# A change to a kernel

A Trainium2 kernel in raw Bass. Each change is traced through the code before it is run; then its result is given, and at the end why.

## The inputs

From the reference program:

~~~python
kernel_name = 'mk_gnn_preln_d4_gnn_r32_db1a64'
~~~

The reference program's inputs, by name, type and shape:

~~~text
x: float32 [3125, 256]
src: int32 [53125]
dst: int32 [53125]
edge_attr_3: float32 [53125, 3]
edge_type_3: int32 [53125]
edge_weight: float32 [53125]
node_type_4: int32 [3125]
L0_gnn_W: float32 [256, 256]
L0_gnn_b: float32 [256]
L0_gnn_W1: float32 [256, 256]
L0_gnn_b1: float32 [256]
L0_gnn_W2: float32 [256, 256]
L0_gnn_b2: float32 [256]
L1_gnn_W: float32 [256, 256]
L1_gnn_b: float32 [256]
L2_gnn_W_Q: float32 [3, 4, 8, 32, 32]
L2_gnn_W_K: float32 [3, 4, 8, 32, 32]
L2_gnn_W_V: float32 [3, 4, 8, 32, 32]
L2_gnn_W_E: float32 [3, 3, 8, 32, 32]
L2_gnn_mu: float32 [3, 8, 3]
L2_gnn_Wo: float32 [3, 256, 256]
L2_gnn_bo: float32 [3, 256]
L2_gnn_ln1_g: float32 [3, 256]
L2_gnn_ln1_b: float32 [3, 256]
L2_gnn_ln2_g: float32 [3, 256]
L2_gnn_ln2_b: float32 [3, 256]
L2_gnn_w1: float32 [3, 256, 1024]
L2_gnn_b1: float32 [3, 1024]
L2_gnn_w2: float32 [3, 1024, 256]
L2_gnn_b2: float32 [3, 256]
L2_gnn_out_g: float32 [256]
L2_gnn_out_b: float32 [256]
L3_gnn_W: float32 [256, 256]
L3_gnn_a_src: float32 [8, 32]
L3_gnn_a_dst: float32 [8, 32]
L3_gnn_edge_W: float32 [256, 3]
L3_gnn_edge_b: float32 [256]
L3_gnn_bias: float32 [256]
~~~

## The kernel

This version passes the check below. Parts that the changes do not touch are left out, as marked.

~~~python
import concourse.bass as bass
from concourse import mybir
from contextlib import ExitStack
F32 = mybir.dt.float32
I32 = mybir.dt.int32
U8 = mybir.dt.uint8
ALU = mybir.AluOpType
ACT = mybir.ActivationFunctionType
AX = mybir.AxisListType
P = 128
N = 3125
NB = 25
NP = NB * P
D = 256
H = 8
HD = D // H
HC = HD + 1
VC = H * HC
E = 53125
T = 418
# ... lines 21 to 25 left out
KT = 4
GT = 2 * GP
NG = NPR // GP
NT = 2 * NPR
U = 5
WT = 16
WP, WQ, WG = WT // 2, WT // 4, NT // WT
RQ = 10
CH = NT // 4
# ... lines 35 to 39 left out
def wait(eng, sem, value):
    if isinstance(value, int) and value <= 0:
        return
    eng.wait_ge(sem, value)
    if not isinstance(value, int):
        eng.nop(nofuse=True)
def at(tensor, index):
    if isinstance(index, int):
        return tensor[:, index, :]
    return tensor[:, bass.ds(index, 1), :].rearrange("p a b -> p (a b)")
def spread(ap, axis, count):
    shape = list(ap.shape)
    shape.insert(axis, count)
    return ap.unsqueeze(axis).broadcast_to(shape)
def load_blocks(nc, engine, c, first, count):
    _, blocks = nc.values_load_multi_w_load_instructions(
        c.block_i[0:1, bass.ds(first + GP, count)], engines=[engine], min_val=0, max_val=NB - 1,
        skip_runtime_bounds_check_because="the table of blocks holds none above NB - 1")
    return blocks
# ... lines 59 to 71 left out
    def sb(self, name, shape, dt=F32):
        return self.stack.enter_context(self.nc.sbuf_tensor(f"{self.name}_{name}", shape, dt))
# ... lines 74 to 121 left out
        turned = [st.sb(f"turned{s}", [P, 2, P]) for s in range(3)]
        stats = st.sb("stats", [P, NB, 6])
        mean, var, gap, shift = (st.sb(x, [P, NB]) for x in ("mean", "var", "gap", "shift"))
        total = st.ps("total", [P, NB + 1])
        flips = [st.ps(f"flips{s}", [P, 512]) for s in range(2)]
        product = [st.ps(f"product{s}", [P, 512]) for s in range(2)]
        cleared, landed, packed, counted, summed, stored = (
            st.sem(x) for x in ("cleared", "landed", "packed", "counted", "summed", "stored"))
        x_landed, w_landed, done, safe, rooted, shifted, normed, flipped, turned_ready, product_ready, taken = (
            st.sem(x) for x in ("x_landed", "w_landed", "done", "safe", "rooted", "shifted", "normed", "flipped",
                                "turned_ready", "product_ready", "taken"))
# ... lines 133 to 255 left out
def source_degrees(nc, c):
    C, SHARE = 11, 4
    BY_SP, BY_ACT, BY_POOL = range(0, 14), range(14, 22), range(22, NPR // 8)
    LO = 64
    HI = NP // LO
    with Stage(nc, "degrees") as st:
        size, size_i, nothing = st.sb("size", [P, NB]), st.sb("size_i", [P, NB], I32), st.sb("nil", [P, NB])
        offset, step = st.sb("offset", [P, NB + 1]), st.sb("step", [P, NB + 1])
        turn_i, turn = st.sb("turn_i", [CH, 2], I32), st.sb("turn", [CH, 2])
# ... lines 265 to 270 left out
        total = st.sb("total", [HI, 3 * LO])
        full, seen = st.sb("full", [P, NB]), st.sb("seen", [P, NB])
        sums, degree = st.ps("sums", [HI, 512]), st.ps("degree", [P, 512])
        rows = st.ps("rows", [P, 512])
        done, numbered, spread_out, tables_ready, split, marked, hot, used, tallied, joined, safe, rooted = (
            st.sem(x) for x in ("done", "numbered", "spread_out", "tables_ready", "split", "marked", "hot", "used",
                                "tallied", "joined", "safe", "rooted"))
        landed, act_landed, pool_landed, laid, scaled = (
            st.sem(x) for x in ("landed", "act_landed", "pool_landed", "laid", "scaled"))
# ... lines 280 to 397 left out
        ends = st.sb("ends", [P, 2, H])
        key_t, differ = st.sb("key_t", [CH, 4, P]), st.sb("differ", [CH, 4, P])
        origin, tail = st.sb("origin", [CH, 4]), st.sb("tail", [H, NT])
# ... lines 401 to 574 left out
def linear(nc, c, name, source, weights, columns, finish, after=None):
    with Stage(nc, name) as st:
        here, here_ready = [st.sb(f"here{s}", [P, D]) for s in range(2)], st.sem("here_ready")
        turned = [st.sb(f"turned{s}", [P, 2, P]) for s in range(2)]
        flips = [st.ps(f"flips{s}", [P, 2, P]) for s in range(2)]
        product = [st.ps(f"product{s}", [P, columns]) for s in range(2)]
        flipped, turned_ready, product_ready, product_free = (
            st.sem(x) for x in ("flipped", "turned_ready", "product_ready", "product_free"))
# ... lines 583 to 609 left out
            def turn(t, s):
                wait(act, flipped, t + 1)
                if not (isinstance(t, int) and t < 2):
                    wait(act, product_ready, t)
                act.activation(turned[s][:, :, :], flips[s][:, :, :], ACT.Copy).then_inc(turned_ready, 1)
# ... lines 615 to 634 left out
        turned = [st.sb(f"turned{s}", [P, 2, P]) for s in range(2)]
        hidden = [st.sb(f"hidden{s}", [P, chunks, P]) for s in range(2)]
        flips = st.ps("flips", [P, 2, P])
        before = [st.ps(f"before{s}", [P, chunks, P]) for s in range(2)]
        product = [st.ps(f"product{s}", [P, D]) for s in range(2)]
        flipped, turned_ready, before_ready, hidden_ready, product_ready, product_free = (
            st.sem(x) for x in ("flipped", "turned_ready", "before_ready", "hidden_ready", "product_ready",
                                "product_free"))
# ... lines 643 to 680 left out
            def turn(t, s):
                wait(act, flipped, t + 1)
                act.activation(turned[s][:, :, :], flips[:, :, :], ACT.Copy).then_inc(turned_ready, 1)
# ... lines 684 to 701 left out
def spread_sum(nc, c, name):
    ring, hots, wides = 4, 3, 8
    with Stage(nc, name) as st:
        rows = [st.sb(f"rows{s}", [P, 4, D]) for s in range(ring)]
        hot = [st.sb(f"hot{s}", [P, 4, P]) for s in range(hots)]
# ... lines 707 to 709 left out
        hot8 = [st.sb(f"hot8_{s}", [P, 4 * P], U8) for s in range(2)]
        turn8 = [st.sb(f"turn8_{s}", [P, 4 * P], U8) for s in range(2)]
# ... lines 712 to 716 left out
        cleared, lowered, identical, spare, hot_ready, same_ready, repeated, moved, row_ready, counted = (
            st.sem(x) for x in ("cleared", "lowered", "identical", "spare", "hot_ready", "same_ready", "repeated",
                                "moved", "row_ready", "counted"))
        mixed_ready, taken, turned, packed, message_ready, delivered = (
            st.sem(x) for x in ("mixed_ready", "taken", "turned", "packed", "message_ready", "delivered"))
        added = [st.sem(f"added{k}") for k in range(KT)]
# ... lines 723 to 725 left out
        quads = NT // 4
# ... lines 727 to 845 left out
        def _(pe):
# ... lines 847 to 866 left out
            for n in range(quads):
                if n % 4 == 0:
                    blocks = load_blocks(nc, mybir.EngineType.PE, c, 2 * n, 8)
# ... lines 870 to 872 left out
def between_sums(nc, c, name, bias, w1, b1, w2, b2, w):
    CN, held = NB // U, 4
# ... lines 875 to 887 left out
    with Stage(nc, name) as st:
        others = [st.sb(f"other{k}", [P, NB, D])[:, :, :] for k in range(2)]
        parts = [c.h, c.acc[:, :, 0:D]] + others
        turned = [st.sb(f"turned{s}", [P, 2, P]) for s in range(3)]
# ... lines 892 to 898 left out
        before = [st.ps(f"before{s}", [P, 512]) for s in range(2)]
        product = [st.ps(f"product{s}", [P, 512]) for s in range(held)]
        landed = [st.sem(f"landed{g}") for g in range(CN)]
        done, paired, summed, flipped, turned_ready, before_ready, hidden_ready, product_ready, product_free = (
# ... lines 903 to 907 left out
        table = c.rows256.rearrange("(b p) d -> p b d", p=P)
# ... lines 909 to 1086 left out
def gather_sum(nc, c, name, table, target, encode, offset):
    ring, hots_held, held = 8, 3, 3
    with Stage(nc, name) as st:
        rows = [st.sb(f"rows{s}", [P, 4, D]) for s in range(ring)]
        hot = [st.sb(f"hot{s}", [P, 4, P]) for s in range(hots_held)]
        sums = [st.ps(f"sums{s}", [P, 512]) for s in range(held)]
# ... lines 1093 to 1095 left out
        code = [st.sb(f"code{s}", [P, 4, D]) for s in range(2)]
        code_ps = [st.ps(f"code_ps{s}", [P, 2, D]) for s in range(2)]
        landed = [st.sem(f"landed{s}") for s in range(ring)]
        hot_ready, sums_ready, added, cleared, coded, code_ready = (
            st.sem(x) for x in ("hot_ready", "sums_ready", "added", "cleared", "coded", "code_ready"))
# ... lines 1101 to 1114 left out
        def _(dve):
            def mark(n):
                wait(dve, sums_ready, 2 * (n - hots_held + 1))
                dve.tensor_tensor(hot[n % hots_held][:, :, :], spread(c.count[:, :], 1, 4),
                                  spread(c.local[:, 4 * n:4 * n + 4], 2, P), ALU.is_equal).then_inc(hot_ready, 1)
            def add(j, b):
                wait(dve, sums_ready, j + 1)
                if j:
                    wait(dve, added, j)
                else:
                    wait(dve, cleared, 1)
                to = at(target, b)[:, 0:D]
                dve.tensor_tensor(to, to, sums[j % held][:, 0:D], ALU.add).then_inc(added, 1)
            def shift(j):
# ... lines 1129 to 1131 left out
                dve.scalar_tensor_tensor(code[j // 2 % 2][:, j % 2 * 2:j % 2 * 2 + 2, :], code_ps[j % 2][:, :, :],
                                         0.0, spread(offset, 1, 2), ALU.max, ALU.add).then_inc(code_ready, 1)
            for n in range(hots_held):
                mark(n)
            dve.tensor_tensor(place[:, :], c.ident[:, 0:FT], c.ident[:, FT:2 * FT], ALU.add).then_inc(spread_out, 1)
            dve.wait_ge(spread_out, 1)
            dve.tensor_tensor(place[:, :], place[:, :], c.ident[:, 2 * FT:3 * FT], ALU.add).then_inc(spread_out, 1)
            dve.wait_ge(spread_out, 2)
            dve.tensor_tensor(place[:, :], place[:, :], c.ident[:, 3 * FT:4 * FT], ALU.add).then_inc(spread_out, 1)
# ... lines 1141 to 1144 left out
            for n in range(NT // 4):
                if n % 4 == 0:
                    blocks = load_blocks(nc, mybir.EngineType.DVE, c, 2 * n, 8)
# ... lines 1148 to 1154 left out
        def _(pe):
# ... lines 1156 to 1163 left out
            def total(j):
                n = j // 2
                wait(pe, hot_ready, n + 1)
                wait(pe, landed[n % ring], 64 * (n // ring + 1))
                wait(pe, added, j - held + 1)
                for k in range(2):
                    u = j % 2 * 2 + k
                    last = pe.matmul(sums[j % held][:, 0:D], hot[n % hots_held][:, u, :], rows[n % ring][:, u, :],
                                     start=k == 0, stop=k == 1)
                last.then_inc(sums_ready, 1)
            pe.wait_ge(spread_out, 4)
            encoded(0)
            for n in range(NT // 4):
# ... lines 1177 to 1179 left out
                total(2 * n + 1)
        @block.sync
        def _(sp):
# ... lines 1183 to 1191 left out
            for n in range(NT // 4):
                sp.wait_ge(code_ready, 2 * n + 2)
                sp.dma_start(c.code_rows[:, 4 * n:4 * n + 4, :], code[n % 2][:, :, :]).then_inc(code_stored[n % 2], 16)
                if n % (FT // 4) == FT // 4 - 1:
                    load_fields(n // (FT // 4) + 2)
            for s in range(2):
                sp.wait_ge(code_stored[s], 16 * (NT // 8))
def fetch(nc, name, copies):
    with Stage(nc, name) as st:
        landed = st.sem("landed")
        block = st.block()
        @block.sync
        def _(sp):
            for to, source in copies:
                sp.dma_start(to, source).then_inc(landed, 16)
# ... lines 1207 to 1215 stand in the diff
        pens = [st.sb(f"pens{k}", [P, 4, P]) for k in range(2)]
# ... lines 1217 to 1230 stand in the diff
        small = st.ps("small", [P, 512])
        flat_ps, below_ps = small[:, 0:P], small[:, P:2 * P]
        seq_ps = small[0:H, 2 * P:2 * P + 2 * WT]
        tops_ps = small[:, 2 * P + 32:2 * P + 32 + 2 * WT]
        shrink_ps = small[:, 2 * P + 64:2 * P + 64 + H]
        if not typed:
            code = [st.sb(f"code{k}", [P, 4, D]) for k in range(codes)]
            code_landed = [st.sem(f"code_landed{k}") for k in range(codes)]
            summed, joined = st.sem("summed"), st.sem("joined")
        landed = [st.sem(f"landed{s}") for s in range(ring)]
        turn_landed, hot_landed, pens_landed = (
# ... lines 1242 to 1339 stand in the diff
                dve.tensor_tensor_scan(climb[:, :], pens[m % 2][:, 0, :], flat_ps, -FAR, ALU.add, ALU.max
                                       ).then_inc(scanned, 1)
            def scan_down(m):
                wait(dve, scanned, 2 * m + 1)
                dve.tensor_tensor_scan(most[:, ::-1], pens[m % 2][:, 1, ::-1], climb[:, ::-1], -FAR, ALU.add, ALU.max
                                       ).then_inc(scanned, 1)
            def spread_ends(m):
                wait(dve, scanned, 2 * m + 2)
                dve.tensor_tensor(ends[:, :, :], spread(c.each[:, :], 2, 2), spread(most[:, 0::P - 1], 1, WT), ALU.mult
                                  ).then_inc(ends_ready, 1)
            def chain_up(m):
                wait(dve, seq_ready, m + 1)
                start = up[(m - 1) % 2][:, 2 * WT - 1:2 * WT] if m else -FAR
                dve.tensor_tensor_scan(up[m % 2][:, :], c.links[:, m * 2 * WT:(m + 1) * 2 * WT], seq_ps, start,
                                       ALU.add, ALU.max).then_inc(chained, 1)
            def chain_down(m):
                wait(dve, chained, 2 * m + 1)
                links = c.links[:, m * 2 * WT + 1:(m + 1) * 2 * WT + 1]
                dve.tensor_tensor_scan(tops[:, ::-1], links[:, ::-1], up[m % 2][:, ::-1], -FAR, ALU.add, ALU.max
                                       ).then_inc(chained, 1)
            def grow(m):
                if m:
                    start = up[(m - 1) % 2][:, 2 * WT - 1:2 * WT]
                    wait(dve, chained, 2 * m + 2)
                    dve.scalar_tensor_tensor(gap[:, :], tops[:, 0:1], start, start, ALU.max, ALU.subtract
                                             ).then_inc(gap_ready, 1)
            def pick_own(m):
                wait(dve, tops_ready, m + 1)
                dve.tensor_tensor(pick[:, :, :], tops_ps.rearrange("p (u s) -> p s u", s=2), spread(c.each[:, :], 1, 2),
                                  ALU.mult).then_inc(picked, 1)
            def join_own(m):
                wait(dve, picked, 2 * m + 1)
                dve.tensor_reduce(other[:, :], pick[:, :, :], AX.X, ALU.add).then_inc(picked, 1)
            def reach_first(m):
                wait(dve, picked, 2 * m + 2)
                dve.scalar_tensor_tensor(raised[:, :], pens[m % 2][:, 2, :], other[:, 0:1], most[:, :], ALU.add, ALU.max
                                         ).then_inc(reached, 1)
            def reach_last(m):
                wait(dve, reached, 2 * m + 1)
                dve.scalar_tensor_tensor(raised[:, :], pens[m % 2][:, 3, :], other[:, 1:2], raised[:, :], ALU.add,
                                         ALU.max).then_inc(reached, 1)
            def lower(m):
                wait(dve, reached, 2 * m + 2)
                wait(dve, below_ready, m)
                dve.tensor_tensor(zz[:, :], flat_ps, raised[:, :], ALU.subtract).then_inc(zz_ready, 1)
# ... lines 1385 to 1594 stand in the diff
    return w.rearrange("(k p) n -> p k n", p=P)
def row(v, n):
    return v.rearrange("(a n) -> a n", a=1)[:, :].broadcast_to([P, n])
def layer0(nc, c, a):
    with Stage(nc, "L0") as st:
        w1, w2, next_w = (st.sb(x, [P, 2, D]) for x in ("w1", "w2", "next_w"))
        b, b2 = st.sb("b", [P, D]), st.sb("b2", [P, D])
        b1 = st.sb("b1", [P, 2])
        c.blanked = st.sem("blanked")
        with ExitStack() as prep:
            def psb(name, shape, dt=F32):
                return prep.enter_context(nc.sbuf_tensor(name, shape, dt))
            c.ones, c.blank = psb("ones", [P, P]), c.acc.rearrange("p b v -> p (b v)")[:, 0:NB * D]
            c.block, c.raw = psb("block", [P, NPR]), psb("raw", [CH, 2, PAIR, EF])
            c.pack, c.first = psb("pack", [P, T, EF]), psb("first", [P, NB + 1])
            c.start_i, c.before = psb("start_i", [P, NPR], I32), psb("before", [P, NB + 1])
# ... lines 1611 to 1629 left out
def opening(nc, c, a, bias):
    CN = NB // U
    kinds, types = a["L2_gnn_W_E"].shape[1], a["L2_gnn_W_Q"].shape[1]
    parts, lots, ring = 2 + kinds, (range(0, 3), range(3, 6), range(6, H)), 6
    with Stage(nc, "open") as st:
# ... lines 1635 to 1642 left out
        turned = [st.sb(f"turned{s}", [P, 4, P]) for s in range(3)]
# ... lines 1644 to 1652 left out
        pool_split, dve_split, act_split, flipped, turned_ready, draft_ready, values_ready, rows_ready, kept = (
            st.sem(x) for x in ("pool_split", "dve_split", "act_split", "flipped", "turned_ready", "draft_ready",
# ... lines 1655 to 1660 left out
        table = c.kv_rows.rearrange("(y n) w -> n y w", y=kinds)
# ... lines 1662 to 1667 left out
        def _(sp):
            def put(t):
# ... lines 1670 to 1672 left out
                sp.dma_start(table[nodes, :, 0:D], key_rows[s][:, :, :]).then_inc(stored[s], 16)
# ... lines 1674 to 1892 left out
def dense(nc, c, a, l, mask):
# ... lines 1894 to 1913 left out
    with Stage(nc, f"L2d{l}") as st:
        wo, w1, w2 = st.sb("wo", [P, 2, D]), st.sb("w1", [P, 2, 4 * D]), st.sb("w2", [P, 8, D])
        b1, rows = st.sb("b1", [P, 8]), st.sb("rows", [P, 6, D])
        total = st.sb("total", [P, NB * H])
        turned = [st.sb(f"turned{s}", [P, 4, P]) for s in range(3)]
# ... lines 1919 to 1923 left out
        before = [st.ps(f"before{s}", [P, 4, P]) for s in range(2)]
        product = [st.ps(f"product{s}", [P, 512]) for s in range(2)]
        draft = [st.ps(f"draft{s}", [P, 512]) for s in range(2)]
        done, divided, moved, flipped, turned_ready, product_ready, product_free, before_ready, hidden_ready = (
# ... lines 1928 to 1940 left out
        table = c.kv_rows.rearrange("(y n) w -> n y w", y=kinds)
        late = draft + [x[:, :, :].rearrange("p j e -> p (j e)") for x in before] + product
# ... lines 1943 to 1947 left out
        here_ready, draft_ready, values_ready, rows_ready, kept = (
            st.sem(x) for x in ("here_ready", "draft_ready", "values_ready", "rows_ready", "kept"))
# ... lines 1950 to 2291 left out
        b1, rows = st.sb("b1", [P, 8]), st.sb("rows", [P, 10, D])
        wide = st.sb("wide", [P, 2, W])
        total = st.sb("total", [P, NB * H])
        turned = [st.sb(f"turned{s}", [P, 2, P]) for s in range(3)]
# ... lines 2296 to 2300 left out
        scaled, part, tops = st.sb("scaled", [P, U, D]), st.sb("part", [P, 2, D]), st.sb("tops", [P, NB, H])
        flips = [st.ps(f"flips{s}", [P, 512]) for s in range(2)]
        before = [st.ps(f"before{s}", [P, 4, P]) for s in range(2)]
        product = [st.ps(f"product{s}", [P, 512]) for s in range(2)]
        last_ps = [st.ps(f"last_ps{s}", [P, 512]) for s in range(2)]
        done, divided, moved, flipped, turned_ready, product_ready, product_free, before_ready, hidden_ready = (
            st.sem(x) for x in ("done", "divided", "moved", "flipped", "turned_ready", "product_ready",
                                "product_free", "before_ready", "hidden_ready"))
# ... lines 2309 to 2441 left out
            def widen():
                dve.wait_ge(last_landed, 16 * last_copies)
                for k in range(2):
                    then(dve.tensor_tensor(part[:, k, :], wide[:, k, 0:D], rows[:, 8, :], ALU.mult))
                    last = dve.tensor_reduce(wide[:, k, D:W], part[:, k, :].rearrange("p (h d) -> p h d", h=H), AX.X, ALU.add)
                then(last)
                dve.sem_inc(wide_ready, 1)
# ... lines 2449 to 2617 left out
        total = st.sb("total", [P, NB * H])
# ... lines 2619 to 2621 left out
        blocks = out[0:full, :].rearrange("(b p) d -> p b d", p=P)
# ... lines 2623 to 2648 left out
        c.q, c.flat = c.x, c.x[:, :, :].rearrange("p b d -> p (b d)")
# ... lines 2650 to 2656 left out
def program(nc, a, out):
    c = Buffers()
    with ExitStack() as ctx:
        def sb(name, shape, dt=F32):
            return ctx.enter_context(nc.sbuf_tensor(name, shape, dt))
        c.ident, c.count = sb("ident", [P, P]), sb("count", [P, P])
# ... lines 2663 to 2670 left out
        c.each, c.head, c.heads = sb("each", [P, WT]), sb("head", [P, H]), sb("heads", [H, P])
# ... lines 2672 to 2674 left out
        c.sum_rows = [nc.dram_tensor(f"sum_rows{k}", [NP + P, D], F32, kind="Internal").ap() for k in range(KT)]
        c.kv_rows = nc.dram_tensor("kv_rows", [3 * NP, 2 * D], F32, kind="Internal").ap()
        c.feature_rows = nc.dram_tensor("feature_rows", [NP, D + H], F32, kind="Internal").ap()
        c.parked = nc.dram_tensor("parked", [NP, D], F32, kind="Internal").ap()
        c.rows256 = nc.dram_tensor("rows256", [NP, D], F32, kind="Internal").ap()
        c.kept_rows = nc.dram_tensor("kept_rows", [NP, D], F32, kind="Internal").ap()
        c.mask_rows = nc.dram_tensor("mask_rows", [NT, 5 * P], F32, kind="Internal").ap()
        c.field_rows = nc.dram_tensor("field_rows", [4, NT, P], F32, kind="Internal").ap()
        c.hot_rows = nc.dram_tensor("hot_rows", [P, NT * P], U8, kind="Internal").ap()
# ... lines 2684 to 2719 left out
~~~

## The check

Each version is built for the chip and then run in the instruction-level simulator with its race detector on. The run must end, and the outputs must be finite and agree with the reference within bounds. A version can fail by a data race, a semaphore race, a deadlock, NaN or inf, wrong values, a read of memory that it has not written, or a refusal by the build. The simulator fills memory that was never written with NaN and refuses most reads of bytes that still belong to an earlier tile.

## Change 1, to the kernel above

~~~diff
--- before.py
+++ after.py
@@ -1207,9 +1207,9 @@
             sp.wait_ge(landed, 16 * len(copies))
 def attend(nc, c, name, table, width, values, typed, spare=()):
     index_of = c.typed_index if typed else c.index[:, :]
-    held, codes = 3, 4
+    held, codes, late, kept, quads = 3, 4, 2 * WQ, 3, WG * WQ
     with Stage(nc, name) as st:
-        ring = RQ if typed else 11
+        ring = 12 if typed else 13
         rows = list(spare) + [st.sb(f"rows{s}", [P, 4, width])[:, :, :] for s in range(ring - len(spare))]
         turn8 = [st.sb(f"turn8_{k}", [P, WT * P], U8) for k in range(2)]
         hot8 = [st.sb(f"hot8_{k}", [P, WT * P], U8) for k in range(2)]
@@ -1217,14 +1217,16 @@
         first_hot = [st.sb(f"first_hot{k}", [H, P]) for k in range(2)]
         turned = [st.sb(f"turned{k}", [P, 4, P]) for k in range(2)]
         hot = [st.sb(f"hot{k}", [P, 4, P]) for k in range(2)]
-        weighted = st.sb("weighted", [P, WT, VC])
-        prods = [st.sb(f"prods{k}", [P, 4, D]) for k in range(2)]
-        score = st.sb("score", [P, WT, H])
+        weighted = [st.sb(f"weighted{k}", [P, 4, VC]) for k in range(kept)]
+        prods = st.sb("prods", [P, 4, D])
+        score = [st.sb(f"score{k}", [P, WT, H]) for k in range(2)]
+        prob = [st.sb(f"prob{k}", [P, WT, H]) for k in range(2)]
         climb, most, raised, zz = (st.sb(x, [P, P]) for x in ("climb", "most", "raised", "zz"))
         ends = st.sb("ends", [P, WT, 2])
         up = [st.sb(f"up{k}", [H, 2 * WT]) for k in range(2)]
         tops = st.sb("tops", [H, 2 * WT])
         gap, fall, diag = st.sb("gap", [H, 1]), st.sb("fall", [H, 1]), st.sb("diag", [H, H])
+        shrink = st.sb("shrink", [P, H])
         pick, other = st.sb("pick", [P, 2, WT]), st.sb("other", [P, 2])
         query = [st.ps(f"query{k}", [P, 4, D]) for k in range(2)]
         sums = [st.ps(f"sums{k}", [P, VC]) for k in range(held)]
@@ -1242,98 +1244,104 @@
             [st.sem(f"{x}_landed{k}") for k in range(2)] for x in ("turn", "hot", "pens"))
         (turned_ready, hot_ready, query_ready, multiplied, score_ready, flat_ready, scanned, ends_ready, seq_ready,
          chained, gap_ready, fall_ready, tops_ready, picked, reached, zz_ready, diag_ready, below_ready, shrink_ready,
-         prob_ready, weighted_ready, sums_ready, added, rescaled) = (
+         shrink_kept, prob_ready, column_ready, weighted_ready, sums_ready, added, rescaled) = (
             st.sem(x) for x in (
                 "turned_ready", "hot_ready", "query_ready", "multiplied", "score_ready", "flat_ready", "scanned",
                 "ends_ready", "seq_ready", "chained", "gap_ready", "fall_ready", "tops_ready", "picked", "reached",
-                "zz_ready", "diag_ready", "below_ready", "shrink_ready", "prob_ready", "weighted_ready", "sums_ready",
-                "added", "rescaled"))
+                "zz_ready", "diag_ready", "below_ready", "shrink_ready", "shrink_kept", "prob_ready", "column_ready",
+                "weighted_ready", "sums_ready", "added", "rescaled"))
         block = st.block()
         def heads(ap):
             return ap.rearrange("p (h d) -> p h d", h=H)
         @block.gpsimd
         def _(pool):
-            for n in range(WG * WQ):
-                wait(pool, weighted_ready, n - ring + 1)
+            for g in range(quads):
+                wait(pool, weighted_ready, g - ring + 1)
                 for u in range(4):
-                    t = n * 4 + u
-                    pool.indirect_dma_start(rows[n % ring][:, u, :], None, table,
+                    t = g * 4 + u
+                    pool.indirect_dma_start(rows[g % ring][:, u, :], None, table,
                                             bass.IndirectOffsetOnAxis(ap=index_of[:, t:t + 1], axis=0)
-                                            ).then_inc(landed[n % ring], 16)
+                                            ).then_inc(landed[g % ring], 16)
             for s in range(ring):
-                pool.wait_ge(landed[s], 64 * len(range(s, WG * WQ, ring)))
+                pool.wait_ge(landed[s], 64 * len(range(s, quads, ring)))
         @block.sync
         def _(sp):
             def load_turn(n):
-                wait(sp, turned_ready, (n - 1) * WQ)
-                sp.dma_start(turn8[n % 2][:, :], c.turned_rows[:, n * WT * P:(n + 1) * WT * P]
-                             ).then_inc(turn_landed[n % 2], 16)
+                if n < WG:
+                    wait(sp, turned_ready, (n - 1) * WQ)
+                    sp.dma_start(turn8[n % 2][:, :], c.turned_rows[:, n * WT * P:(n + 1) * WT * P]
+                                 ).then_inc(turn_landed[n % 2], 16)
             def load_hot(n):
-                wait(sp, hot_ready, (n - 1) * WQ)
-                sp.dma_start(hot8[n % 2][:, :], c.hot_rows[:, n * WT * P:(n + 1) * WT * P]
-                             ).then_inc(hot_landed[n % 2], 16)
+                if 0 <= n < WG:
+                    wait(sp, hot_ready, (n - 1) * WQ)
+                    sp.dma_start(hot8[n % 2][:, :], c.hot_rows[:, n * WT * P:(n + 1) * WT * P]
+                                 ).then_inc(hot_landed[n % 2], 16)
             def load_pens(n):
-                wait(sp, zz_ready, n - 1)
-                wait(sp, shrink_ready, n - 2)
-                own = c.mask_rows[n * WT:(n + 1) * WT, 0:4 * P]
-                sp.dma_start(pens[n % 2][:, :, :].rearrange("p k e -> p (k e)"), spread(own, 1, H)
-                             ).then_inc(pens_landed[n % 2], 16)
-                sp.dma_start(first_hot[n % 2][:, :], c.mask_rows[n * WT:n * WT + 1, 4 * P:5 * P].broadcast_to([H, P])
-                             ).then_inc(pens_landed[n % 2], 16)
-            def load_codes(n):
-                if not typed:
-                    for q in range(n * WQ, (n + 1) * WQ):
-                        wait(sp, multiplied, q - codes + 1)
-                        sp.dma_start(code[q % codes][:, :, :], c.code_rows[:, 4 * q:4 * q + 4, :]
-                                     ).then_inc(code_landed[q % codes], 16)
+                if n < WG:
+                    wait(sp, zz_ready, n - 1)
+                    wait(sp, shrink_ready, n - 2)
+                    own = c.mask_rows[n * WT:(n + 1) * WT, 0:4 * P]
+                    sp.dma_start(pens[n % 2][:, :, :].rearrange("p k e -> p (k e)"), spread(own, 1, H)
+                                 ).then_inc(pens_landed[n % 2], 16)
+                    sp.dma_start(first_hot[n % 2][:, :], c.mask_rows[n * WT:n * WT + 1, 4 * P:5 * P].broadcast_to([H, P])
+                                 ).then_inc(pens_landed[n % 2], 16)
+            def load_code(g):
+                if not typed and g < quads:
+                    wait(sp, multiplied, g - codes + 1)
+                    sp.dma_start(code[g % codes][:, :, :], c.code_rows[:, 4 * g:4 * g + 4, :]
+                                 ).then_inc(code_landed[g % codes], 16)
             load_turn(0)
-            for n in range(WG):
-                load_codes(n)
-                if n + 1 < WG:
-                    load_turn(n + 1)
+            for g in range(codes - 1):
+                load_code(g)
+            load_turn(1)
+            for n in range(WG + 1):
+                load_code(n * WQ + 3)
                 load_pens(n)
-                load_hot(n)
+                load_code(n * WQ + 4)
+                load_hot(n - 1)
+                load_code(n * WQ + 5)
+                load_turn(n + 2)
+                load_code(n * WQ + 6)
         @block.vector
         def _(dve):
-            def product(n, q):
-                quad = n * WQ + q
-                wait(dve, query_ready, quad + 1)
-                if typed:
-                    wait(dve, landed[quad % ring], 64 * (quad // ring + 1))
-                    other = rows[quad % ring][:, :, 0:D]
-                else:
-                    wait(dve, code_landed[quad % codes], 16 * (quad // codes + 1))
-                    other = code[quad % codes][:, :, :]
-                dve.tensor_tensor(prods[q % 2][:, :, :], query[q % 2][:, :, :], other, ALU.mult).then_inc(multiplied, 1)
-            def reduce(n, q):
-                quad = n * WQ + q
-                wait(dve, multiplied, quad + 1)
-                own = score[:, 4 * q:4 * q + 4, :]
-                last = dve.tensor_reduce(own.rearrange("p k h -> p (k h)"),
-                                         prods[q % 2][:, :, :].rearrange("p k (h d) -> p (k h) d", h=H), AX.X, ALU.add)
-                if typed:
-                    if q == WQ - 1:
+            def product(g):
+                if g < quads:
+                    wait(dve, query_ready, g + 1)
+                    wait(dve, score_ready if typed else summed, g)
+                    if typed:
+                        wait(dve, landed[g % ring], 64 * (g // ring + 1))
+                        other = rows[g % ring][:, :, 0:D]
+                    else:
+                        wait(dve, code_landed[g % codes], 16 * (g // codes + 1))
+                        other = code[g % codes][:, :, :]
+                    dve.tensor_tensor(prods[:, :, :], query[g % 2][:, :, :], other, ALU.mult).then_inc(multiplied, 1)
+            def reduce(g):
+                if g < quads:
+                    n, q = g // WQ, g % WQ
+                    wait(dve, multiplied, g + 1)
+                    own = score[n % 2][:, 4 * q:4 * q + 4, :]
+                    last = dve.tensor_reduce(own.rearrange("p k h -> p (k h)"),
+                                             prods[:, :, :].rearrange("p k (h d) -> p (k h) d", h=H), AX.X, ALU.add)
+                    if typed:
                         last.then_inc(score_ready, 1)
-                else:
-                    last.then_inc(summed, 1)
-            def join(n, q):
-                if not typed:
-                    quad = n * WQ + q
-                    own = score[:, 4 * q:4 * q + 4, :]
-                    wait(dve, landed[quad % ring], 64 * (quad // ring + 1))
-                    wait(dve, summed, quad + 1)
-                    dve.tensor_tensor(own, own, rows[quad % ring][:, :, D:D + H], ALU.add).then_inc(joined, 1)
-                    if q == WQ - 1:
-                        wait(dve, joined, quad + 1)
-                        flat = score[:, :, :].rearrange("p u h -> p (u h)")
-                        dve.scalar_tensor_tensor(flat, flat, 0.2, flat, ALU.mult, ALU.max).then_inc(score_ready, 1)
-            def add(m, j, b):
-                wait(dve, sums_ready, m * WP + j + 1)
-                wait(dve, added, m * WP + j)
-                if j == 0:
-                    wait(dve, rescaled, m)
-                dve.tensor_tensor(at(c.acc, b), at(c.acc, b), sums[(m * WP + j) % held][:, :], ALU.add
-                                  ).then_inc(added, 1)
+                    else:
+                        last.then_inc(summed, 1)
+                        wait(dve, landed[g % ring], 64 * (g // ring + 1))
+                        wait(dve, summed, g + 1)
+                        last = dve.tensor_tensor(own, own, rows[g % ring][:, :, D:D + H], ALU.add)
+                        if q == WQ - 1:
+                            last.then_inc(joined, 1)
+                            wait(dve, joined, n + 1)
+                            flat = score[n % 2][:, :, :].rearrange("p u h -> p (u h)")
+                            dve.scalar_tensor_tensor(flat, flat, 0.2, flat, ALU.mult, ALU.max).then_inc(score_ready, 1)
+            def add(w, k, b):
+                if 0 <= w < quads:
+                    j = 2 * w + k
+                    wait(dve, sums_ready, j + 1)
+                    wait(dve, added, j)
+                    if w % WQ == 0 and k == 0:
+                        wait(dve, rescaled, w // WQ)
+                    dve.tensor_tensor(at(c.acc, b), at(c.acc, b), sums[j % held][:, :], ALU.add).then_inc(added, 1)
             def scan_up(m):
                 wait(dve, flat_ready, m + 1)
                 wait(dve, pens_landed[m % 2], 32 * (m // 2 + 1))
@@ -1385,210 +1393,188 @@
             def spread_fall(m):
                 if m:
                     wait(dve, fall_ready, m)
+                    wait(dve, shrink_ready, m - 1)
                     dve.scalar_tensor_tensor(diag[:, :], c.ident[0:H, 0:H], fall[:, :], c.ident[0:H, 0:H], ALU.mult,
                                              ALU.subtract).then_inc(diag_ready, 1)
-            def weigh(m, q):
-                quad = m * WQ + q
-                wait(dve, prob_ready, m + 1)
-                dve.tensor_tensor(
-                    weighted[:, 4 * q:4 * q + 4, :].rearrange("p k (h d) -> p k h d", h=H)[:, :, :, 0:HD],
-                    rows[quad % ring][:, :, values:values + D].rearrange("p k (h d) -> p k h d", h=H),
-                    weighted[:, 4 * q:4 * q + 4, HD::HC].unsqueeze(3).broadcast_to([P, 4, H, HD]), ALU.mult
-                ).then_inc(weighted_ready, 1)
+            def weigh(w):
+                if 0 <= w < quads:
+                    q = w % WQ
+                    wait(dve, prob_ready, w // WQ + 1)
+                    wait(dve, sums_ready, 2 * (w - kept + 1))
+                    dve.tensor_tensor(
+                        weighted[w % kept][:, :, :].rearrange("p k (h d) -> p k h d", h=H)[:, :, :, 0:HD],
+                        rows[w % ring][:, :, values:values + D].rearrange("p k (h d) -> p k h d", h=H),
+                        prob[w // WQ % 2][:, 4 * q:4 * q + 4, :].unsqueeze(3).broadcast_to([P, 4, H, HD]), ALU.mult
+                    ).then_inc(weighted_ready, 1)
             def rescale(m, b):
-                if m:
-                    wait(dve, shrink_ready, m)
+                if 0 < m < WG:
+                    wait(dve, shrink_kept, m)
                     wait(dve, added, m * WP)
-                    dve.scalar_tensor_tensor(heads(at(c.acc, b)), spread(shrink_ps, 2, HC), 1.0, heads(at(c.acc, b)),
+                    dve.scalar_tensor_tensor(heads(at(c.acc, b)), spread(shrink[:, :], 2, HC), 1.0, heads(at(c.acc, b)),
                                              ALU.add, ALU.mult).then_inc(rescaled, 1)
             dve.memset(c.acc[:, :, :], 0.0)
-            for n in range(WG + 1):
-                m = n - 1
-                more, chain, tail = n < WG, m >= 0, m >= 1
-                if chain:
-                    blocks = load_blocks(nc, mybir.EngineType.DVE, c, max(m - 1, 0) * WP, 2 * WP if tail else WP)
-                    before, now = blocks[0:WP], blocks[-WP:]
-                if more:
-                    product(n, 0)
+            for n in range(WG + 3):
+                m, g = n - 1, n * WQ
+                chain, tail = 0 <= m < WG, n >= 2
+                if tail:
+                    blocks = load_blocks(nc, mybir.EngineType.DVE, c, (n - 2) * WP - 2, WP)
+                else:
+                    blocks = [0] * WP
+                weigh(g - late)
+                product(g)
+                reduce(g)
+                add(g - late - 1, 0, blocks[0])
+                add(g - late - 1, 1, blocks[1])
                 if chain:
                     scan_up(m)
-                if tail:
-                    add(m - 1, 3, before[3])
-                if chain:
                     scan_down(m)
-                if more:
-                    reduce(n, 0)
-                if chain:
                     spread_ends(m)
-                if tail:
-                    add(m - 1, 4, before[4])
-                if more:
-                    join(n, 0)
-                    product(n, 1)
+                weigh(g + 1 - late)
+                product(g + 1)
+                reduce(g + 1)
+                rescale(n - 2, blocks[2])
+                add(g - late, 0, blocks[2])
+                add(g - late, 1, blocks[3])
                 if chain:
                     chain_up(m)
-                if tail:
-                    add(m - 1, 5, before[5])
-                if chain:
                     chain_down(m)
-                if more:
-                    reduce(n, 1)
-                if chain:
                     grow(m)
-                if tail:
-                    add(m - 1, 6, before[6])
+                weigh(g + 2 - late)
+                product(g + 2)
+                reduce(g + 2)
+                add(g + 1 - late, 0, blocks[4])
+                add(g + 1 - late, 1, blocks[5])
                 if chain:
                     pick_own(m)
-                if more:
-                    join(n, 1)
-                if chain:
                     join_own(m)
                     reach_first(m)
                     reach_last(m)
                     spread_fall(m)
                     lower(m)
-                if more:
-                    product(n, 2)
-                if tail:
-                    add(m - 1, 7, before[7])
-                if chain:
-                    weigh(m, 0)
-                    rescale(m, now[0])
-                if more:
-                    reduce(n, 2)
-                if chain:
-                    weigh(m, 1)
-                    add(m, 0, now[0])
-                if more:
-                    product(n, 3)
-                    join(n, 2)
-                if chain:
-                    weigh(m, 2)
-                    add(m, 1, now[1])
-                if more:
-                    reduce(n, 3)
-                    join(n, 3)
-                if chain:
-                    weigh(m, 3)
-                    add(m, 2, now[2])
-            for j in range(3, WP):
-                add(WG - 1, j, now[j])
+                product(g + 3)
+                reduce(g + 3)
+                weigh(g + 3 - late)
+                add(g + 2 - late, 0, blocks[6])
+                add(g + 2 - late, 1, blocks[7])
         @block.scalar
         def _(act):
-            def turn(n, q):
-                quad = n * WQ + q
-                if n < WG:
+            def turn(g):
+                if g < quads:
+                    n, q = g // WQ, g % WQ
                     wait(act, turn_landed[n % 2], 16 * (n // 2 + 1))
-                    wait(act, query_ready, quad - 1)
-                    act.activation(turned[quad % 2][:, :, :].rearrange("p u e -> p (u e)"),
+                    wait(act, query_ready, g - 1)
+                    act.activation(turned[g % 2][:, :, :].rearrange("p u e -> p (u e)"),
                                    turn8[n % 2][:, q * 4 * P:(q + 1) * 4 * P], ACT.Copy).then_inc(turned_ready, 1)
-            def widen(m, q):
-                quad = m * WQ + q
-                if 0 <= m < WG:
+            def widen(w):
+                if 0 <= w < quads:
+                    m, q = w // WQ, w % WQ
                     wait(act, hot_landed[m % 2], 16 * (m // 2 + 1))
-                    wait(act, sums_ready, (quad - 1) * 2)
-                    act.activation(hot[quad % 2][:, :, :].rearrange("p u e -> p (u e)"),
+                    wait(act, sums_ready, (w - 1) * 2)
+                    act.activation(hot[w % 2][:, :, :].rearrange("p u e -> p (u e)"),
                                    hot8[m % 2][:, q * 4 * P:(q + 1) * 4 * P], ACT.Copy).then_inc(hot_ready, 1)
             def drop(m):
-                if m >= 1:
+                if 0 < m < WG:
                     wait(act, gap_ready, m)
                     act.activation(fall[:, :], gap[:, :], ACT.Exp, scale=c.linked[:, m:m + 1]).then_inc(fall_ready, 1)
             def soften(m):
-                if m >= 0:
+                if 0 <= m < WG:
                     wait(act, below_ready, m + 1)
-                    wait(act, sums_ready, m * WP)
-                    act.activation(weighted[:, :, HD::HC], below_ps.rearrange("p (u h) -> p u h", h=H), ACT.Exp
+                    wait(act, weighted_ready, (m - 1) * WQ)
+                    act.activation(prob[m % 2][:, :, :].rearrange("p u h -> p (u h)"), below_ps, ACT.Exp
                                    ).then_inc(prob_ready, 1)
-            for q in range(WQ):
-                turn(0, q)
-            for n in range(WG + 1):
-                m = n - 1
-                widen(m, 1)
-                turn(n + 1, 0)
-                drop(m)
-                turn(n + 1, 1)
-                soften(m)
-                widen(m, 2)
-                turn(n + 1, 2)
-                widen(m, 3)
-                turn(n + 1, 3)
-                widen(n, 0)
+            def keep_shrink(m):
+                if 0 < m < WG:
+                    wait(act, shrink_ready, m)
+                    wait(act, rescaled, m - 1)
+                    act.activation(shrink[:, :], shrink_ps, ACT.Copy).then_inc(shrink_kept, 1)
+            def column(w):
+                if 0 <= w < quads:
+                    q = w % WQ
+                    wait(act, prob_ready, w // WQ + 1)
+                    wait(act, sums_ready, 2 * (w - kept + 1))
+                    act.activation(weighted[w % kept][:, :, HD::HC], prob[w // WQ % 2][:, 4 * q:4 * q + 4, :], ACT.Copy
+                                   ).then_inc(column_ready, 1)
+            for g in range(3):
+                turn(g)
+            for n in range(WG + 2):
+                m, g = n - 1, n * WQ
+                for s in range(WQ):
+                    widen(g + s - late + 1)
+                    turn(g + s + 3)
+                    if s == 2:
+                        drop(m)
+                    if s == 3:
+                        keep_shrink(m)
+                        soften(m)
+                    column(g + s - late + 1)
         @block.tensor
         def _(pe):
-            def ask(n, q, b):
-                quad = n * WQ + q
-                wait(pe, turned_ready, quad + 1)
-                wait(pe, multiplied, quad - 1)
-                for u in range(4):
-                    last = pe.matmul(query[q % 2][:, u, :], turned[quad % 2][:, u, :], at(c.q, b[2 * q + u // 2]),
-                                     start=True, stop=True)
-                last.then_inc(query_ready, 1)
-            def total(m, j):
-                if m >= 0:
-                    quad = m * WQ + j // 2
-                    wait(pe, weighted_ready, quad + 1)
-                    wait(pe, hot_ready, quad + 1)
-                    wait(pe, added, m * WP + j - held + 1)
-                    for k in range(2):
-                        last = pe.matmul(sums[(m * WP + j) % held][:, :], hot[quad % 2][:, j % 2 * 2 + k, :],
-                                         weighted[:, 2 * j + k, :], start=k == 0, stop=k == 1)
+            def ask(g, first, second):
+                if g < quads:
+                    wait(pe, turned_ready, g + 1)
+                    wait(pe, multiplied, g - 1)
+                    for u in range(4):
+                        last = pe.matmul(query[g % 2][:, u, :], turned[g % 2][:, u, :],
+                                         at(c.q, second if u // 2 else first), start=True, stop=True)
+                    last.then_inc(query_ready, 1)
+            def total(w, k):
+                if 0 <= w < quads:
+                    j = 2 * w + k
+                    wait(pe, weighted_ready, w + 1)
+                    wait(pe, column_ready, w + 1)
+                    wait(pe, hot_ready, w + 1)
+                    wait(pe, added, j - held + 1)
+                    for u in range(2):
+                        last = pe.matmul(sums[j % held][:, :], hot[w % 2][:, 2 * k + u, :],
+                                         weighted[w % kept][:, 2 * k + u, :], start=u == 0, stop=u == 1)
                     last.then_inc(sums_ready, 1)
             def flatten(n):
-                wait(pe, score_ready, n + 1)
-                wait(pe, zz_ready, n)
-                wait(pe, prob_ready, n)
-                wait(pe, rescaled, n - 1)
-                pe.transpose(flat_ps, score[:, :, :].rearrange("p u h -> p (u h)"), c.ident[:, :]
-                             ).then_inc(flat_ready, 1)
+                if n < WG:
+                    wait(pe, score_ready, (n + 1) * WQ if typed else n + 1)
+                    wait(pe, prob_ready, n)
+                    wait(pe, shrink_kept, n - 1)
+                    pe.transpose(flat_ps, score[n % 2][:, :, :].rearrange("p u h -> p (u h)"), c.ident[:, :]
+                                 ).then_inc(flat_ready, 1)
             def sequence(m):
-                wait(pe, ends_ready, m + 1)
-                pe.matmul(seq_ps, c.head[:, :], ends[:, :, :].rearrange("p u s -> p (u s)"), start=True, stop=True
-                          ).then_inc(seq_ready, 1)
+                if 0 <= m < WG:
+                    wait(pe, ends_ready, m + 1)
+                    pe.matmul(seq_ps, c.head[:, :], ends[:, :, :].rearrange("p u s -> p (u s)"), start=True, stop=True
+                              ).then_inc(seq_ready, 1)
             def expand(m):
-                wait(pe, chained, 2 * m + 2)
-                pe.matmul(tops_ps, c.heads[:, :], tops[:, :], start=True, stop=True).then_inc(tops_ready, 1)
+                if 0 <= m < WG:
+                    wait(pe, chained, 2 * m + 2)
+                    pe.matmul(tops_ps, c.heads[:, :], tops[:, :], start=True, stop=True).then_inc(tops_ready, 1)
             def unflatten(m):
-                wait(pe, zz_ready, m + 1)
-                if m:
-                    wait(pe, diag_ready, m)
-                    pe.matmul(shrink_ps, first_hot[m % 2][:, :], diag[:, :], start=True, stop=True
-                              ).then_inc(shrink_ready, 1)
-                pe.transpose(below_ps, zz[:, :], c.ident[:, :]).then_inc(below_ready, 1)
-            near = load_blocks(nc, mybir.EngineType.PE, c, 0, WP)
-            ask(0, 0, near)
-            ask(0, 1, near)
-            for n in range(WG + 1):
-                m = n - 1
-                more, ahead, chain = n < WG, n + 1 < WG, m >= 0
-                if more:
-                    blocks = load_blocks(nc, mybir.EngineType.PE, c, n * WP, 2 * WP if ahead else WP)
-                    now, near = blocks[0:WP], blocks[WP:]
-                total(m - 1, 6)
-                if chain:
-                    sequence(m)
-                total(m - 1, 7)
-                if more:
-                    ask(n, 2, now)
-                if chain:
-                    expand(m)
-                if more:
-                    ask(n, 3, now)
-                if chain:
-                    unflatten(m)
-                total(m, 0)
-                total(m, 1)
-                if ahead:
-                    ask(n + 1, 0, near)
-                total(m, 2)
-                total(m, 3)
-                if ahead:
-                    ask(n + 1, 1, near)
-                if more:
-                    flatten(n)
-                total(m, 4)
-                total(m, 5)
-            for j in range(6, WP):
-                total(WG - 1, j)
+                if 0 <= m < WG:
+                    wait(pe, zz_ready, m + 1)
+                    if m:
+                        wait(pe, diag_ready, m)
+                        pe.matmul(shrink_ps, first_hot[m % 2][:, :], diag[:, :], start=True, stop=True
+                                  ).then_inc(shrink_ready, 1)
+                    pe.transpose(below_ps, zz[:, :], c.ident[:, :]).then_inc(below_ready, 1)
+            near = load_blocks(nc, mybir.EngineType.PE, c, 0, WQ)
+            ask(0, near[0], near[1])
+            ask(1, near[2], near[3])
+            for n in range(WG + 2):
+                m, g = n - 1, n * WQ
+                if n < WG:
+                    near = load_blocks(nc, mybir.EngineType.PE, c, n * WP + WQ, WP)
+                total(g - late, 0)
+                ask(g + 2, near[0], near[1])
+                total(g - late, 1)
+                sequence(m)
+                total(g + 1 - late, 0)
+                ask(g + 3, near[2], near[3])
+                total(g + 1 - late, 1)
+                expand(m)
+                total(g + 2 - late, 0)
+                ask(g + 4, near[4], near[5])
+                total(g + 2 - late, 1)
+                unflatten(m)
+                ask(g + 5, near[6], near[7])
+                flatten(n)
+                total(g + 3 - late, 0)
+                total(g + 3 - late, 1)
 class Buffers:
     pass
 def matrix(w):
~~~

### Trace

1. The hunks, in order.
 - `attend` header: adds `late = 8`, `kept = 3` and `quads = WG*WQ`; the ring of `rows` goes 10→12 (typed) and 11→13.
 - Buffers: `weighted` becomes three [P,4,VC] slots, `prods` one, `score` and `prob` two each; `shrink` is an SBUF [P,H].
 - Semaphores: `shrink_kept` and `column_ready` are new.
 - Pool and SP: the same loads, SP's reordered.
 - DVE: `product`, `reduce`, `add`, `weigh` and `rescale` take a quad number; `rescale` reads SBUF `shrink`.
 - ACT: `soften` writes `prob`; `keep_shrink` (reads PSUM `shrink_ps`) and `column` are new.
 - PE: `total` runs eight quads late, and `flatten` and `unflatten` move.

2. Space. Typed, with width 2·D taken from `kv_rows`: two more row slots are 2·8192 B, `weighted` goes 16896→12672, `prods` saves 4096, and score, prob and shrink add 512+1024+32, a net of about +9.6 KiB. Untyped: 2·4224 −4224−4096+1568 = +1696 B. The lengths of `spare` and of the outer buffers are left out, so no total can be formed.

3. Does the DVE pipeline get its quads? At trip n, g=4n. `weigh(g-8)` needs `prob_ready` n-1. ACT gives it at trip n-1, s=3, in `soften(n-2)`, just before `column(g-8)`. PE `total(g-8,0)` waits `added` 2g-18, meaning adds through quad g-10, which are done. `total(g-8,1)` waits 2g-17, which is `add(g-9,0)`, placed after `reduce(g)`; `product(g)` uses `ask(g)` from PE trip n-1. No cycle here.

4. Later in the trip. `ask(g+4)` waits `multiplied` g+3, `product(g+2)`, which needs only `ask(g+2)`. `ask(g+5)` after `unflatten` waits `multiplied` g+4, `product(g+3)`, which DVE issues after `lower`, and which needs `ask(g+3)`. `flatten(n)` waits `prob_ready` n: `soften(n-1)` needs the below transpose, already issued ahead of it on PE. ACT's preceding `widen(g-4)` needs `sums_ready` 2(g-5), totals through g-6, also ahead of `unflatten`. `turn(g+6)` needs `ask(g+4)`. Closed.

5. SP. Trip n issues code g+3 (`multiplied` g), pens n (`zz_ready` n-1), code g+4, hot n-1 (`hot_ready` 4(n-2)), code g+5, turn n+2 (`turned_ready` 4(n+1), given by `turn(g+3)` at s=0), code g+6. The first use of hot n-1 is `widen(g-4)` at s=3. No wait looks ahead of its producer.

6. Pool. Gather g overwrites after `weighted_ready >= g-ring+1`. The product and the D:D+H read of a quad precede its `weigh` on DVE. Before `product(g+3)`, `weigh(g-6)` is done, so with ring 12 or 13 gather g+3 is free. Closed.

7. Ends. PE and ACT run n to WG+1: the last real `total` is quad g+3-8 = 4·WG-1. DVE runs to WG+2: `add(g-9,...)` = 4·WG-1. At n=2, `first = -2` becomes index GP-2 of `block_i`, and those two values belong to w=-1, which `0 <= w` skips. At n=WG+2 the last index is GP+NPR+5. The width of `block_i` and GP are left out.

8. Do blocks match quads? `blocks[0]` is pair (n-2)·8-2 = 2(g-9) and `blocks[2]` is 2(g-8), the first pair of window n-2, used by `rescale(n-2)`. `add` for that window waits `rescaled` n-2, and `rescale` waits `added` (n-2)·8. Values are right.

9. Reuse of slots. `score[n%2]` is written at trip n after DVE passed `flat_ready` n-1, so `flatten(n-2)` has read it. `prob[m%2]` waits `weighted_ready` 4(m-1), past window m-2; its other reader `column` is on ACT itself, which by then has waited in `widen(4m)` for `sums_ready` 2(4m-1), totals that PE issues after its wait on `column_ready`. `weighted[w%3]` waits `sums_ready` 2(w-2), totals through w-3, in both writers. `prods` is single, but `product` waits for the previous reduction. `shrink`: `keep_shrink(m)` waits `rescaled` m-1. `diag` gains `shrink_ready` m-1. All closed.

10. Untyped join. Only the q=3 addition increments `joined`, yet the following `scalar_tensor_tensor` reads all four quarters. The earlier ones are older on the DVE's FIFO, separated from the reader by several DVE instructions, including a waited one. Closed.

11. New operands. `column` writes [P,4,8] with step HC from [P,4,8], fp32 in SBUF on ACT. `rescale` reads two SBUF tensors starting at the same partition. Both legal. `keep_shrink` reads PSUM on ACT, which is legal as an access; its neighbours in the bank need checking.

12. `small` is [P,512] fp32, exactly one 2 KiB bank, holding `flat_ps`, `below_ps`, `seq_ps`, `tops_ps` and `shrink_ps`. Is every reader of it apart from the PE's next write?
 - `scan_up` and the next write `sequence(m)`: `ends_ready` follows both scans.
 - `chain_up` and `expand`: `chained` 2m+2.
 - `pick_own` and `lower`, then `unflatten`: `zz_ready` m+1.
 - `soften` and `flatten(m+1)`: `prob_ready` m+1.
 - `keep_shrink(m-1)` and `flatten(m)`: `shrink_kept` m-1.
 Remaining: `keep_shrink(m)` and the second write inside `unflatten(m)`.

13. In `unflatten(m)`, PE issues the `shrink_ps` matmul with `.then_inc(shrink_ready, 1)` and then at once `pe.transpose(below_ps, zz[:, :], ...)`, with no wait between. ACT's `keep_shrink` has `wait(act, shrink_ready, m)` and `wait(act, rescaled, m - 1)`, then reads `shrink_ps` on all 128 partitions. Neither wait speaks of the transpose: on ACT `below_ready` m+1 is waited on only in `soften(m)`, which comes after `keep_shrink(m)`.

14. Did the old code have the same overlap? There `rescale(m)` read `shrink_ps` on DVE after `weigh(m, 0)`, whose `wait(dve, prob_ready, m + 1)` puts it after the transpose and after ACT's read of `below_ps`. The removed `flatten` waits on `prob_ready` n and `rescaled` n-1 guarded disjoint columns, so they only served the bank. The new code loses that order in one place.

15. First trip with it: m=1, n=2. `rescaled` >= 0 is skipped. ACT at s=3 can already stand at `shrink_ready` 1 while PE waits for `zz_ready` 2 and `diag_ready` 1. The 8-column matmul ends, releases ACT, and the 128-column transpose follows directly. The Trainium skill's PSUM page says a TensorE write and a ScalarE read in one bank and quadrant at once raise `PSUM_COLLISION`, disjoint columns included.

16. Weighing. The counts show no deadlock, values and slot reuse hold, and space stays unprovable. The fault supported by printed lines is ACT's read of `shrink_ps` unordered against PE's write of `below_ps` in the same bank, met from window 1 onward. The forecast is a race report for a PSUM bank conflict.

Verdict before the run: it fails with a data race (chance of passing: 22 in 100).

### Result

The version failed with a data race.

~~~text
PsumBankConflict: PSUM bank conflict (core 0): Activation READ(L2a0_small) and the earlier PE WRITE(L2a0_small) both use PSUM bank 7, partitions 0-31, and nothing orders them: the earlier instruction is PE instruction #2962 and engine Activation is only synchronized with PE instructions through #2961.
Prior Instruction I-34319 :  PE Matmult out=[dt.float32@L2a0_small_set+128:[[512, 128], [1, 128]]] in=[dt.float32@ident_set:[[128, 128], [1, 128]], dt.float32@L2a0_zz_set:[[128, 128], [1, 128]]] start_tensor_calc=True stop_tensor_calc=True is_transpose=True tile_size=(128, 128) tile_position=(0, 0)  update:S[L2a0_below_ready]++1
Current Instruction I-32783 : ACT Activation wait:S[L2a0_shrink_ready]>=1 out=[dt.float32@L2a0_shrink_set:[[8, 128], [1, 8]]] in=[dt.float32@L2a0_small_set+320:[[512, 128], [1, 8]], 0, 1, 0] func=ActivationFunctionType.Copy  update:S[L2a0_shrink_kept]++1
~~~

## Trying a fix

Steps 13 to 15 found this fault. PE #2962 is the `below_ps` transpose from `unflatten(1)`; #2961 is the shrink matmul. ACT's wait `shrink_ready>=1` reaches only #2961, yet `keep_shrink(1)` reads offset 320 of `small`, in bank 7, where the transpose writes offset 128.

~~~diff
--- before.py
+++ after.py
@@ -1486,4 +1486,5 @@
                 if 0 < m < WG:
                     wait(act, shrink_ready, m)
+                    wait(act, below_ready, m + 1)
                     wait(act, rescaled, m - 1)
                     act.activation(shrink[:, :], shrink_ps, ACT.Copy).then_inc(shrink_kept, 1)
~~~

`below_ready` at m+1 counts the transpose of `unflatten(m)`, so both PE writes precede ACT's read. `flatten(m + 1)` still waits for `prob_ready`, given after that read. The transpose does not depend on `keep_shrink(m)`, and `soften(m)` makes the same wait directly afterwards, so no cycle appears. No buffer grows. The remaining risk is a later fault hidden by the early stop. Chance of passing: 84 in 100.

The patched version passed the check.

The pass confirms that the wait on `below_ready` m+1 closes the reported conflict and that no later fault was hidden; the patched version was not run on a chip. The patch cures the fault. It gives up only the overlap of the copy from `shrink_ps` with the transpose, which the bank forbids. `shrink_ready` m is now implied by the added wait, so keeping that line is harmless. No other place needs mending.

## Why change 1 failed

The deciding rule is to order accesses of two engines by bank and quadrant rather than by address. It is in the message and on the Trainium skill's PSUM page. Before the change, `rescale(m)` read `shrink_ps` after the `wait(dve, prob_ready, m + 1)` of `weigh(m, 0)`, so the transpose had ended. By that page an overlap on a chip raises `PSUM_COLLISION` and mostly corrupts the read, so a chip can be harmed (not run).

The trace in hindsight. The forecast was right. Step 13 decided it, after step 12 listed the bank's readers; step 15 gave the window of the message, m = 1.

Step 14 is false in "The removed `flatten` waits on `prob_ready` n and `rescaled` n-1": `wait(pe, prob_ready, n)` stands in the new `flatten`, and step 12 relies on it. Gone are `zz_ready` n and `rescaled` n-1, with `shrink_kept` n-1 added.

Step 1 is false in that `rescale` takes a quad number: it is `rescale(m, b)`, called with the window `n - 2`.

Step 4 is false in that `product(g+2)` "needs only `ask(g+2)`": it also waits for the earlier reduction and for landed data, and it follows on DVE, among others, `chain_up(m)`, which waits for `sequence(m)`. PE issues `sequence(m)` before `ask(g+4)`, so the conclusion stays.

Step 2 is false in "about +9.6 KiB": 16384 - 4224 - 4096 + 1568 = 9632 B, about 9.4 KiB.

Steps 2 and 7 left space, GP and the width of `block_i` open. The race report shows that the build accepted the space, and the patched version passed with the same buffers and indices.

To carry over. When a read of PSUM moves to another engine or an earlier place, list every access by another engine to the same bank and quadrant, with the producer's writes after the one waited on and disjoint columns included, and find the wait that orders each with the read.
